# A change to a kernel

A Trainium2 kernel in raw Bass. Each change is traced through the code before it is run; then its result is given, and at the end why.

## The inputs

From the reference program:

~~~python
kernel_name = 'mk_adj_preln_d2_adj_r2_da2dc6'
_drawn_inputs = setup_inputs
def setup_inputs(seed: int=0):
    np.random.seed(seed)
    _w = jnp.asarray
    def _rec_inputs():
        import jax
        import jax.numpy as jnp
        _gk = jax.random.key(seed)
        x = -0.0002037 + 1 * jax.random.normal(jax.random.fold_in(_gk, 1), (5000, 128), jnp.float32)
        _a = jax.random.bernoulli(jax.random.fold_in(_gk, 2), 0.0004, (5000, 5000))
        _a = jnp.logical_or(_a, jnp.swapaxes(_a, -1, -2))
        _a = jnp.logical_or(_a, jnp.eye(5000, dtype=bool))
        _af = _a.astype(jnp.float32)
        adj = _af
        return (x, adj)
    x, adj = _rec_inputs()
    def _L0_gnn_setup():
        import jax, jax.numpy as jnp
        import numpy as np
        N = 5000
        F = 128
        C = 16
        AL = 0.1
        EPS = 1e-12
        key = jax.random.key(seed)
        k1, k2, k3, k4 = jax.random.split(key, 4)
        A = (jax.random.uniform(k1, (N, N)) > 0.99).astype(jnp.float32)
        x = jax.random.normal(k2, (N, F), dtype=jnp.float32)
        h0 = jax.random.normal(k3, (N, F), dtype=jnp.float32)
        labels = jax.random.randint(k4, (N,), 0, C)
        y = jax.nn.one_hot(labels, C, dtype=jnp.float32)
        return {'input': x, 'A': A, 'h0': h0, 'y': y}
    _L0_gnn_all = _L0_gnn_setup()
    _L0_gnn_in = {k: v for k, v in _L0_gnn_all.items() if k in ('h0', 'y')}
    del _L0_gnn_all
    def _L1_gnn_setup():
        import jax, jax.numpy as jnp
        import numpy as np
        N = 5000
        NFEAT = 128
        NHID = 128
        key = jax.random.key(seed)
        k1, k2, k3, k4 = jax.random.split(key, 4)
        x = jax.random.normal(k1, (N, NFEAT), dtype=jnp.float32)
        adj = jax.random.uniform(k2, (N, N), dtype=jnp.float32)
        stdv = 1.0 / np.sqrt(NHID)
        weight = jax.random.uniform(k3, (2 * NFEAT, NHID), dtype=jnp.float32, minval=-stdv, maxval=stdv)
        bias = jax.random.uniform(k4, (NHID,), dtype=jnp.float32, minval=-stdv, maxval=stdv)
        return {'x': x, 'adj': adj, 'weight': weight, 'bias': bias}
    _L1_gnn_all = _L1_gnn_setup()
    _L1_gnn_in = {k: v for k, v in _L1_gnn_all.items() if k in ('weight', 'bias')}
    del _L1_gnn_all
    return {'x': x, 'adj': adj, 'L0_gnn_h0': _L0_gnn_in['h0'], 'L0_gnn_y': _L0_gnn_in['y'], 'L1_gnn_weight': _L1_gnn_in['weight'], 'L1_gnn_bias': _L1_gnn_in['bias']}
def setup_inputs(seed=0):
    import zlib
    import numpy as np
    out = dict(_drawn_inputs(seed))
    spreads = {}
    factors = {'L1_gnn_bias': 3.172}
    for name, (base, spread) in spreads.items():
        noise = np.random.default_rng([zlib.crc32(name.encode()), seed]).standard_normal(out[name].shape)
        drawn = base * np.exp(spread * noise) if base else spread * noise
        out[name] = jnp.asarray(drawn.astype(out[name].dtype))
    for name, factor in factors.items():
        out[name] = (out[name] * factor).astype(out[name].dtype)
    return out
~~~

## The kernel

This version passes the check below. Parts that the changes do not touch are left out, as marked.

~~~python
from contextlib import ExitStack
import concourse.bass as bass
from concourse import mybir
F32 = mybir.dt.float32
F16 = mybir.dt.float16
BF16 = mybir.dt.bfloat16
F8 = mybir.dt.float8e4
U8 = mybir.dt.uint8
U32 = mybir.dt.uint32
I32 = mybir.dt.int32
ALU = mybir.AluOpType
ACT = mybir.ActivationFunctionType
AX = mybir.AxisListType
P = 128
# ... lines 15 to 17 left out
def binary_path(nc, x, adj, h0, y, weight, bias, out, unfit):
    N, F = x.shape
    C = y.shape[1]
    FULL = N // P
    REST = N - FULL * P
    TILES = FULL + 1
    SIDE = 4
    WIDE = SIDE * P
    STRIPS = TILES // SIDE
    LAST = STRIPS - 1
    CHUNK = 8
    CHUNKS = TILES // CHUNK
    HALF = CHUNK * P // 2
    BANKS = 4
# ... lines 32 to 38 left out
    SUM = 2 * F + 1
    SCALE = 4096.0
    OTHER = 2.0 ** -12
# ... lines 42 to 48 stand in the diff
        return [nodes_of(SIDE * s + a) if isinstance(s, int) else P for a in range(SIDE)]
    def wide(s):
        return sum(parts(s))
    ctx = ExitStack()
    with ctx:
        def sb(name, shape, dt=F32):
            return ctx.enter_context(nc.sbuf_tensor(name, shape, dt))
        def bank(name):
            return ctx.enter_context(nc.psum_tensor(name, [P, WIDE], F32))
        def sem(name):
            return ctx.enter_context(nc.semaphore(name))
        raw = sb("raw", [P, CHUNKS, SIDE, CHUNK * P])
        first = sb("first", [P, TILES, SUM], F16)
# ... lines 62 to 67 stand in the diff
        sums = sb("sums", [P, SIDE, SUM])
        labels = sb("labels", [P, TILES, C])
        hot = sb("hot", [P, TILES, C])
        classes = sb("classes", [P, C])
        label = sb("label", [P, TILES])
        label_t = sb("label_t", [TILES, P], BF16)
        stats = sb("stats", [P, TILES, 6])
        mean2 = sb("mean2", [P, TILES])
        variance = sb("variance", [P, TILES])
        total = sb("total", [P, SIDE])
        less_mean = sb("less_mean", [P, SIDE])
        apart = sb("apart", [P, TILES])
# ... lines 80 to 82 left out
        scaled = sb("scaled", [P, 2, WIDE])
        norm = sb("norm", [P, SIDE])
        some = sb("some", [P, TILES])
        equal = sb("equal", [P, TILES])
        some_all = sb("some_all", [P, STRIPS, TILES])
        equal_all = sb("equal_all", [P, STRIPS, TILES])
        ident = sb("ident", [P, P])
        ones = sb("ones", [P, P])
        tenth = sb("tenth", [P, 1])
        tiny = sb("tiny", [P, 1])
        ident16 = sb("ident16", [TILES, TILES], BF16)
        w = sb("w", [F, 2, F])
        b_all = sb("b_all", [P, F])
        eps = sb("eps", [P, 1])
        bad = sb("bad", [P, 4])
        real = sb("real", [P, 1])
        def support_bank(q, k):
            return turn_ps[BANKS - 1] if first_of(q) else sum_ps[k]
        kept_dram = nc.dram_tensor("kept_dram", [STRIPS, P, TILES, WIDE], U8, kind="Internal").ap()
        h0_stage = second[:, :, :].bitcast(F32)
        spare = raw[:, :, :, :].rearrange("p c a f -> p (c a f)")[:, KEPT * TILES * WIDE // 4:]
        own, own_t, support_t, partial, result = (spare[:, k * WIDE:(k + 1) * WIDE] for k in range(5))
        inner, outer = (spare[:, k * WIDE:k * WIDE + STRIPS * TILES] for k in (5, 6))
        kept_slots = raw[:, :, :, :].rearrange("p c a f -> p (c a f)").bitcast(F8)
        def kept_slot(k):
            return kept_slots[:, k * TILES * WIDE:(k + 1) * TILES * WIDE].rearrange("p (t i) -> p t i", i=WIDE)
# ... lines 109 to 115 stand in the diff
        w_loaded = sem("w_loaded")
        raw_start = sem("raw_start")
        raw_in = [sem(f"raw_in{c}") for c in range(CHUNKS)]
        spilled = [sem(f"spilled{c}") for c in range(CHUNKS)]
        kept_in = [sem(f"kept_in{k}") for k in range(KEPT)]
# ... lines 121 to 141 left out
        counted = sem("counted")
        sums_copied = sem("sums_copied")
        norm_ready = sem("norm_ready")
        x1_ready = sem("x1_ready")
        vector_steps = sem("vector_steps")
        pool_steps = sem("pool_steps")
        support_cleared = sem("support_cleared")
        own_joined = sem("own_joined")
        own_turned = sem("own_turned")
        operands = sem("operands")
        supported = sem("supported")
        product = sem("product")
        result_ready = sem("result_ready")
        stored = sem("stored")
# ... lines 156 to 158 left out
        passed = {e: sem(f"passed_{e}") for e in ("sp", "pe", "act", "v", "pool")}
# ... lines 160 to 162 left out
        def by_tile(ap):
            return ap[0:FULL * P, :].rearrange("(t p) f -> p t f", p=P)
        def over_strips(eng, body, stop=LAST):
            body(0)
            with eng.Fori(1, stop) as s:
                body(s)
# ... lines 169 to 180 stand in the diff
            if exact and isinstance(s, int) and s == LAST:
                return [(P, slice(SIDE * s, FULL), 0, SIDE - 1), (REST, slice(FULL, TILES), SIDE - 1, 1)]
            return [(P, bass.ds(s * SIDE, SIDE), 0, SIDE)]
# ... lines 184 to 193 left out
        def chunk_columns(c):
            return c * CHUNK * P, min(N, (c + 1) * CHUNK * P)
        with nc.Block() as block:
            @block.sync
            def _(sp):
                sp.dma_start(labels[:, 0:FULL, :], by_tile(y)).then_inc(y_loaded, 16)
                sp.wait_ge(constants, 2)
                sp.dma_start(labels[0:REST, FULL, :], y[FULL * P:N, :]).then_inc(y_loaded, 16)
                sp.dma_start(nodes[0:REST, FULL, :], x[FULL * P:N, :]).then_inc(x_loaded[X_PIECES - 1], 16)
                for k in range(X_PIECES):
                    lo, hi = k * PIECE, min(FULL, (k + 1) * PIECE)
                    sp.dma_start(nodes[:, lo:hi, :], x[lo * P:hi * P, :].rearrange("(t p) f -> p t f", p=P)
                                 ).then_inc(x_loaded[k], 16)
                def load(s, c):
                    lo, hi = chunk_columns(c)
                    full = sum(n == P for n in parts(s))
                    sp.dma_start(raw[:, c, 0:full, 0:hi - lo],
                                 adj[bass.ds(s * WIDE, full * P), lo:hi].rearrange("(a p) f -> p a f", p=P)
                                 ).then_inc(raw_in[c], 16)
                    if full < SIDE:
                        sp.dma_start(raw[0:REST, c, full, 0:hi - lo], adj[FULL * P:N, lo:hi]).then_inc(raw_in[c], 16)
                for cols, loaded in ((slice(0, HALF), raw_start), (slice(HALF, CHUNK * P), raw_in[0])):
                    sp.dma_start(raw[:, 0, :, cols], adj[0:WIDE, cols].rearrange("(a p) f -> p a f", p=P)
                                 ).then_inc(loaded, 16)
                for c in range(1, CHUNKS):
                    load(0, c)
                hs = h0_stage.rearrange("p t f -> p (t f)").rearrange("p (t f) -> p t f", f=F)
                sp.wait_ge(constants, CONSTANTS)
                sp.dma_start(hs[:, 0:FULL, :], by_tile(h0)).then_inc(h0_loaded, 16)
                sp.dma_start(hs[0:REST, FULL, :], h0[FULL * P:N, :]).then_inc(h0_loaded, 16)
                sp.dma_start(w[:, :, :], weight.rearrange("(k p) n -> p k n", p=F)).then_inc(w_loaded, 16)
                sp.dma_start(b_all[:, :], bias.rearrange("(o n) -> o n", o=1).to_broadcast([P, F])
                             ).then_inc(w_loaded, 16)
                def strip(s):
                    for c in range(CHUNKS):
# ... lines 229 to 234 stand in the diff
                                         .rearrange("s p t i -> p (s t) i"),
# ... lines 236 to 242 stand in the diff
                for k in range(KEPT):
                    fetch(k, k)
                sp.wait_ge(result_ready, 1)
                full = SIDE - 1
# ... lines 247 to 263 stand in the diff
                pe.wait_ge(constants, CONSTANTS)
                pe.wait_ge(labelled, 1)
                nc.tensor.transpose(turn_ps[0][0:TILES, 0:P], label[:, :], ident[:, :]).then_inc(label_turned, 1)
                pe.wait_ge(label_turn_copied, 1)
                for g in range(STRIPS):
                    if g >= SIDE:
                        pe.wait_ge(label_rows, g - SIDE + 1)
                    for a in range(SIDE):
                        t = g * SIDE + a
                        last = nc.tensor.matmul(sum_ps[g % SIDE][:, a * P:(a + 1) * P],
                                                ident16[:, t:t + 1].to_broadcast([TILES, P]), label_t[:, :],
# ... lines 275 to 278 left out
                def turn(s, j):
                    c = j // CHUNK
                    if first_of(s) and j < HALF // P:
                        if j == 0:
                            pe.wait_ge(raw_start, 16)
                    elif j % CHUNK == (HALF // P if first_of(s) and c == 0 else 0):
                        pe.wait_ge(raw_in[c], s * 16 + (16 if not isinstance(s, int) or s < LAST else 32))
                    pe.wait_ge(masked_ready, s * TILES + (j + 1))
                    col = (j % CHUNK) * P
                    for a, n in enumerate(parts(s)):
                        last = nc.tensor.transpose(turn_ps[j % BANKS][0:nodes_of(j), a * P:a * P + n],
                                                   raw[0:n, c, a, col:col + nodes_of(j)], ident[0:n, 0:n])
                    last.then_inc(turned, 1)
                def multiply(s, j):
                    pe.wait_ge(masked_ready, s * TILES + (j + 1 + BANKS))
                    if j % SIDE == 0 and isinstance(s, int) and s == 0:
                        pe.wait_ge(split, j // SIDE + 1)
                    pe.sem_inc(passed["pe"], 1)
                    for a, n in enumerate(parts(s)):
                        if j == 0 and not first_of(s):
# ... lines 299 to 305 left out
                def strip(s):
                    for j in range(TILES):
# ... lines 308 to 312 left out
                        elif j >= TILES - LAG and (not isinstance(s, int) or s < LAST):
                            turn(s + 1, j + LAG - TILES)
                        multiply(s, j)
                over_strips(pe, strip, LAST - 1)
                def turn_own(q):
                    pe.wait_ge(own_joined, q + 1)
                    pe.sem_inc(passed["pe"], 1)
                    for a in range(SIDE):
                        last = nc.tensor.transpose(turn_ps[0][:, a * P:(a + 1) * P], own[:, a * P:(a + 1) * P], ident[:, :])
                    last.then_inc(own_turned, 1)
                def multiply_own(q):
                    pe.wait_ge(operands, q * 2 + 1)
                    if not first_of(q):
                        pe.wait_ge(product_read, q)
                    pe.sem_inc(passed["pe"], 1)
                    for a in range(SIDE):
                        last = nc.tensor.matmul(turn_ps[1][:, a * F:(a + 1) * F], own_t[:, a * P:(a + 1) * P],
                                                w[:, 0, :], start=True, stop=True)
                    last.then_inc(product, 1)
                def finish(q):
                    pe.wait_ge(operands, q * 2 + 2)
                    pe.sem_inc(passed["pe"], 1)
                    for a in range(SIDE):
                        last = nc.tensor.matmul(turn_ps[2][:, a * F:(a + 1) * F], support_t[:, a * P:(a + 1) * P],
# ... lines 337 to 346 stand in the diff
                        for part in range(2):
                            last = nc.tensor.matmul(support_bank(q, k)[:, 0:wide(s)], second[:, j, part * F:(part + 1) * F],
                                                    src[:, j, 0:wide(s)],
                                                    start=j == 0 and part == 0, stop=j == TILES - 1 and part == 1)
                        if not first_of(q):
# ... lines 352 to 356 left out
                                multiply_own(q)
                    last.then_inc(supported, 1)
                    if first_of(q):
                        turn_own(q)
                        multiply_own(q)
                pe.wait_ge(w_loaded, 32)
                over_strips2(pe, strip2)
                finish(STRIPS - 1)
                pe.wait_ge(bad_ready, 1)
                nc.tensor.matmul(turn_ps[3][0:1, 0:1], bad[:, 3:4], ones[:, 0:1],
                                 start=True, stop=True).then_inc(bad_summed, 1)
            @block.scalar
            def _(act):
                act.wait_ge(constants, CONSTANTS)
                nc.scalar.activation(tiny[:, :], eps[:, :], ACT.Sqrt, bias=eps[:]).then_inc(warmed, 1)
                act.wait_ge(warmed, 1)
                act.wait_ge(label_turned, 1)
                nc.scalar.activation(label_t[:, :], turn_ps[0][0:TILES, 0:P], ACT.Copy).then_inc(label_turn_copied, 1)
                for g in range(STRIPS):
                    act.wait_ge(spread_out, g + 1)
                    nc.scalar.activation(label_row[:, g * WIDE:(g + 1) * WIDE], sum_ps[g % SIDE][:, :],
                                         ACT.Copy).then_inc(label_rows, 1)
                act.wait_ge(varied, 1)
                nc.scalar.activation(spread[:, :], variance[:, :], ACT.Sqrt, bias=eps[:],
                                     scale=1.0 / (F * SCALE ** 2)).then_inc(rooted, 1)
                def rectify(index, buffer, s, tiles, layer):
# ... lines 383 to 390 left out
                    for a in tiles:
                        k = s * SIDE + a if layer == 1 else a
                        last = nc.scalar.activation(scaled[:, buffer, a * F:(a + 1) * F], nodes[:, s * SIDE + a, :],
                                                    ACT.Relu, bias=offset[:, k:k + 1], scale=gain[:, k:k + 1])
# ... lines 395 to 399 left out
                def keep_high(index, buffer, target, s):
                    act.wait_ge(rectified, index + 1)
                    act.sem_inc(passed["act"], 1)
                    for rows, tiles, lo, n in pieces(s, target is second):
                        last = nc.scalar.activation(target[0:rows, tiles, 0:F],
# ... lines 405 to 416 left out
                def add_squares(s, tiles):
                    act.wait_ge(mean_ready, s + 1)
                    act.sem_inc(passed["act"], 1)
                    for a in tiles:
                        last = nc.scalar.activation(scaled[:, 0, a * F:(a + 1) * F], nodes[:, s * SIDE + a, :], ACT.Square,
                                                    bias=less_mean[:, a:a + 1], accum_out=variance[:, a:a + 1])
# ... lines 423 to 430 left out
                        nc.scalar.activation(sums[0:n, a, :], sum_ps[a][0:n, 0:SUM], ACT.Copy).then_inc(sums_copied, 1)
                def strip(s):
# ... lines 433 to 444 stand in the diff
                            if j == 0:
                                rectify(0, 0, 0, range(SIDE), 1)
# ... lines 447 to 454 left out
                        else:
# ... lines 456 to 461 left out
                            if j == AT_ROOT:
                                act.wait_ge(varied, s + 1)
                                nc.scalar.activation(spread[:, 0:SIDE], variance[:, 0:SIDE], ACT.Sqrt, bias=eps[:],
# ... lines 465 to 470 left out
                copy_sums(LAST, range(SIDE))
                add_up(LAST, range(SIDE))
# ... lines 473 to 478 left out
                def strip2(s, q, r, k):
                    act.wait_ge(own_turned, q + 1)
                    nc.scalar.activation(own_t[:, :], turn_ps[0][:, :], ACT.Copy, scale=1.0 / SCALE).then_inc(operands, 1)
# ... lines 482 to 486 left out
            def _(v):
                done = [0]
                def link(instruction):
                    done[0] += 1
                    instruction.then_inc(vector_steps, 1)
                    v.wait_ge(vector_steps, done[0])
                v.wait_ge(constants, CONSTANTS)
                v.wait_ge(y_loaded, 32)
                link(nc.vector.tensor_scalar(hot[:, :, :], labels[:, :, :], 1.0, None, ALU.is_equal))
                weighted = scaled[:, :, :].rearrange("p a f -> p (a f)")[:, 0:TILES * C].rearrange("p (t c) -> p t c", c=C)
                link(nc.vector.tensor_tensor(weighted, hot[:, :, :],
                                             classes[:, :].unsqueeze(1).to_broadcast([P, TILES, C]), ALU.mult))
                nc.vector.reduce_sum(label[:, :], weighted, AX.X).then_inc(labelled, 1)
                v.wait_ge(labelled, 1)
                v.sem_inc(masked_ready, BANKS)
# ... lines 502 to 515 left out
                def make_mask(s, j):
                    nc.vector.tensor_scalar(mask[:, j % MASKS, :], label_row[:, bass.ds(s * WIDE, WIDE)],
                                            label[:, j:j + 1], OTHER, ALU.is_equal, ALU.max).then_inc(mask_made, 1)
# ... lines 519 to 535 left out
                    def link(instruction):
                        step[0] += 1
                        instruction.then_inc(vector_steps, 1)
                        v.wait_ge(vector_steps, (s - 1) * LINKS + (before + step[0]))
# ... lines 540 to 568 left out
                def strip2(s, q, r, k):
# ... lines 570 to 575 left out
                    if not first_of(q):
                        v.wait_ge(result_ready, q)
                    v.wait_ge(product, q * 2 + 1)
                    each(lambda rows, tiles, lo, n: nc.vector.tensor_tensor(
                        cols(partial, rows, lo, n), cols(turn_ps[1], rows, lo, n),
                        b_all[0:rows, :].unsqueeze(1).to_broadcast([rows, n, F]), ALU.add)).then_inc(added, 1)
                    v.wait_ge(added, q * 2 + 1)
                    v.wait_ge(product, q * 2 + 2)
                    each(lambda rows, tiles, lo, n: nc.vector.tensor_tensor(
                        cols(partial, rows, lo, n), cols(partial, rows, lo, n), cols(turn_ps[2], rows, lo, n),
# ... lines 586 to 588 left out
                    if not first_of(q):
                        v.wait_ge(stored, q * 16 + 16)
                    each(lambda rows, tiles, lo, n: nc.vector.scalar_tensor_tensor(
                        out=cols(result, rows, lo, n), in0=cols(partial, rows, lo, n), scalar=0.0,
                        in1=nodes[0:rows, tiles, :], op0=ALU.max, op1=ALU.add)).then_inc(result_ready, 1)
                def check():
                    v.wait_ge(counted, STRIPS * CHUNKS + CHUNKS)
                    link(nc.vector.tensor_scalar(inner[:, :], flat(equal_all), ROUND, ROUND, ALU.add, ALU.subtract))
                    link(nc.vector.tensor_tensor(outer[:, :], flat(equal_all), inner[:, :], ALU.subtract))
                    link(nc.vector.scalar_tensor_tensor(out=inner[:, :], in0=outer[:, :], scalar=1.0 / OTHER,
                                                        in1=inner[:, :], op0=ALU.mult, op1=ALU.add))
                    link(nc.vector.tensor_tensor(outer[:, :], flat(some_all), inner[:, :], ALU.subtract))
                    link(nc.vector.reduce_sum(bad[:, 0:1], outer[:, :], AX.X))
                    zeros = weighted
                    link(nc.vector.tensor_scalar(zeros, labels[:, :, :], 0.0, None, ALU.is_equal))
                    for at, (counts, number) in enumerate(((hot[:, :, :], 1.0), (zeros, C - 1.0))):
                        link(nc.vector.reduce_sum(apart[:, :], counts, AX.X))
                        link(nc.vector.tensor_scalar(apart[:, :], apart[:, :], number, None, ALU.not_equal))
                        link(nc.vector.tensor_tensor(apart[:, FULL:TILES], apart[:, FULL:TILES], real[:, :], ALU.mult))
                        link(nc.vector.reduce_sum(bad[:, at + 1:at + 2], apart[:, :], AX.X))
                    nc.vector.reduce_sum(bad[:, 3:4], bad[:, 0:3], AX.X).then_inc(bad_ready, 1)
                over_strips2(v, strip2, check)
                v.wait_ge(bad_summed, 1)
                link(nc.vector.tensor_scalar(bad[0:1, 0:1], turn_ps[3][0:1, 0:1], 0.0, None, ALU.is_gt))
                nc.vector.tensor_copy(unfit[:, :], bad[0:1, 0:1]).then_inc(verdict, 1)
                v.wait_ge(verdict, 1)
            @block.gpsimd
            def _(pool):
                constant = [0]
                def known(instruction):
                    constant[0] += 1
                    instruction.then_inc(constants, 1)
                def then(instruction):
                    known(instruction)
                    pool.wait_ge(constants, constant[0])
                known(nc.gpsimd.memset(labels[:, FULL, :], 0.0))
                known(nc.gpsimd.memset(nodes[:, FULL, :], 0.0))
                known(nc.gpsimd.iota(classes[:, :], pattern=[[1, C]], base=0, channel_multiplier=0,
                                     allow_small_or_imprecise_dtypes=True))
                known(nc.gpsimd.memset(eps[:, :], LN_EPS / SCALE ** 2))
                then(nc.gpsimd.memset(ones[:, :], 1.0))
                then(nc.gpsimd.affine_select(out=ident[:, :], in_=ones[:, :], compare_op=ALU.is_equal, fill=0.0,
                                             base=0, pattern=[[-1, P]], channel_multiplier=1))
                known(nc.gpsimd.tensor_copy(ident16[:, :], ident[0:TILES, 0:TILES]))
                known(nc.gpsimd.memset(tenth[:, :], ALPHA))
# ... lines 634 to 639 stand in the diff
                then(nc.gpsimd.memset(first[:, 0:FULL, SUM - 1], 1.0))
                known(nc.gpsimd.tensor_copy(first[:, FULL, SUM - 1:SUM], real[:, :]))
                assert constant[0] == CONSTANTS
                pool.wait_ge(constants, CONSTANTS)
                done = [0]
                def link(instruction):
                    done[0] += 1
                    instruction.then_inc(pool_steps, 1)
                    pool.wait_ge(pool_steps, done[0])
# ... lines 649 to 653 left out
                def split_low(index, buffer, target, s):
                    pool.wait_ge(high_ready, index + 1)
                    pool.sem_inc(passed["pool"], 1)
                    for rows, tiles, lo, n in pieces(s, target is second):
                        last = nc.gpsimd.tensor_tensor(target[0:rows, tiles, F:2 * F],
                                                       buffered(buffer)[0:rows, lo:lo + n, :],
                                                       target[0:rows, tiles, 0:F], ALU.subtract)
                    last.then_inc(split, 1)
                def centre(k):
# ... lines 663 to 665 left out
                    link(nc.gpsimd.tensor_tensor(buffered(k % 2), nodes[:, tiles, :],
                                                 gain[:, tiles].unsqueeze(2).to_broadcast([P, SIDE, F]), ALU.mult))
# ... lines 668 to 684 left out
                def put_counts(s, c):
                    pool.wait_ge(masked_ready, s * TILES + ((c + 1) * CHUNK + BANKS))
# ... lines 687 to 694 left out
                    def link(instruction):
                        step[0] += 1
                        instruction.then_inc(pool_steps, 1)
                        if first_of(s):
                            pool.wait_ge(pool_steps, before + step[0])
                        else:
                            pool.wait_ge(pool_steps, (s - 1) * LINKS + (before + STARTED + step[0]))
                        pool.sem_inc(passed["pool"], 1)
                    return link
                def residual(s, link):
                    pool.wait_ge(norm_ready, s + 1)
                    pool.sem_inc(passed["pool"], 1)
                    tiles = bass.ds(s * SIDE, SIDE)
                    link(nc.gpsimd.tensor_tensor(buffered(1), sums[:, :, 0:F], sums[:, :, F:2 * F], ALU.add))
                    link(nc.gpsimd.tensor_tensor(buffered(1), buffered(1),
                                                 norm[:, :].unsqueeze(2).to_broadcast([P, SIDE, F]), ALU.mult))
                    nc.gpsimd.tensor_tensor(nodes[:, tiles, :], nodes[:, tiles, :], buffered(1),
                                            ALU.add).then_inc(x1_ready, 1)
                def strip(s):
                    link = linker(s)
                    put_counts(s, 0)
                    if not first_of(s):
# ... lines 717 to 722 left out
                    if not first_of(s):
# ... lines 724 to 726 left out
                residual(LAST, link)
                split_low(2 * STRIPS - 1, 0, second, LAST)
                def strip2(s, q, r, k):
                    if first_of(q):
                        pool.wait_ge(split, 2 * STRIPS)
                        pool.sem_inc(passed["pool"], 1)
                        nc.gpsimd.memset(support_t[:, wide(LAST):WIDE], 0.0).then_inc(support_cleared, 1)
                        pool.wait_ge(support_cleared, 1)
                    else:
                        pool.wait_ge(own_turned, q)
                    pool.sem_inc(passed["pool"], 1)
                    tiles = bass.ds(s * SIDE, SIDE)
                    nc.gpsimd.tensor_tensor(own.rearrange("p (a f) -> p a f", f=F), second[:, tiles, 0:F], second[:, tiles, F:2 * F],
                                            ALU.add).then_inc(own_joined, 1)
                over_strips2(pool, strip2)
def general_path(nc, x, adj, h0, y, weight, bias, out, guard):
    N, F = x.shape
    C = y.shape[1]
    FULL = N // P
    REST = N - FULL * P
    TILES = FULL + 1
# ... lines 748 to 750 left out
    def rows(k):
        return P if k < FULL else REST
    ctx = ExitStack()
    with ctx:
        def sb(name, shape):
            return ctx.enter_context(nc.sbuf_tensor("g_" + name, shape, F32))
        def bank(name):
            return ctx.enter_context(nc.psum_tensor("g_" + name, [P, GROUP * P], F32))
        def sem(name):
            return ctx.enter_context(nc.semaphore("g_" + name))
        raw = sb("raw", [P, N])
# ... lines 762 to 764 left out
        labels = sb("labels", [P, TILES, C])
# ... lines 766 to 769 left out
        stats = sb("stats", [P, TILES, 6])
# ... lines 771 to 780 left out
        support_t = sb("support_t", [F, P])
        w = sb("w", [F, 2, F])
        b_row = sb("b_row", [1, F])
        ones = sb("ones", [P, P])
# ... lines 785 to 808 left out
        result_ready = sem("result_ready")
        stored = sem("stored")
# ... lines 811 to 815 left out
        def by_tile(ap):
            return ap[0:FULL * P, :].rearrange("(t p) f -> p t f", p=P)
        with nc.Block() as block:
            @block.gpsimd
            def _(pool):
                with guard(pool):
                    nc.gpsimd.memset(ones[:], 1.0).then_inc(constants, 1)
# ... lines 823 to 829 left out
            def _(sp):
                with guard(sp):
                    for whole, part in ((nodes, x), (start, h0), (labels, y)):
                        sp.dma_start(whole[:, 0:FULL, :], by_tile(part)).then_inc(loaded, 16)
                        sp.dma_start(whole[0:REST, FULL, :], part[FULL * P:N, :]).then_inc(loaded, 16)
                    sp.dma_start(w[:, :, :], weight.rearrange("(k p) n -> p k n", p=F)).then_inc(loaded, 16)
                    sp.dma_start(b_row[:, :], bias.rearrange("(o n) -> o n", o=1)).then_inc(loaded, 16)
                    for layer in range(2):
                        def load(t, n):
                            sp.wait_ge(turned, (t + layer * TILES) * GROUPS + 1)
                            sp.dma_start(raw[0:n, :], adj[bass.ds(t * P, n), :]).then_inc(raw_loaded, 16)
                        over_tiles(sp, load)
                    sp.wait_ge(result_ready, TILES)
                    sp.dma_start(by_tile(out), nodes[:, 0:FULL, :]).then_inc(stored, 16)
                    sp.dma_start(out[FULL * P:N, :], nodes[0:REST, FULL, :]).then_inc(stored, 16)
                    sp.wait_ge(stored, 32)
            @block.tensor
            def _(pe):
                with guard(pe):
# ... lines 849 to 861 left out
                    for layer in range(2):
                        pe.wait_ge(hidden_ready, TILES * (layer + 1))
                        def tile(t, n):
                            at = t + layer * TILES
                            pe.wait_ge(raw_loaded, at * 16 + 16)
                            def turn(g):
                                pe.wait_ge(ready, at * GROUPS + (g + 1))
# ... lines 869 to 879 left out
                            pe.wait_ge(tile_done, at + 1)
                            for g in range(GROUPS):
                                if g + 1 < GROUPS:
                                    turn(g + 1)
                                pe.wait_ge(ready, at * GROUPS + (g + 1 + SLOTS))
# ... lines 885 to 909 left out
            def _(act):
                with guard(act):
                    act.wait_ge(constants, 5)
                    for layer in range(2):
                        act.wait_ge(moments_ready, layer + 1)
                        nc.scalar.activation(spread[:], variance[:], ACT.Sqrt,
                                             bias=eps[:]).then_inc(spread_ready, 1)
            @block.vector
            def _(v):
                with guard(v):
                    done = [0]
                    def looped(body):
                        per_tile = [0]
                        before = done[0]
                        def one(t, n):
                            step = [0]
                            def link(instruction):
                                step[0] += 1
                                instruction.then_inc(vector_steps, 1)
                                v.wait_ge(vector_steps, t * per_tile[0] + (before + step[0]))
# ... lines 930 to 932 left out
                            def link(instruction):
                                step[0] += 1
                                instruction.then_inc(vector_steps, 1)
                                v.wait_ge(vector_steps, before + step[0])
# ... lines 937 to 944 left out
                        def link(instruction):
                            done[0] += 1
                            instruction.then_inc(vector_steps, 1)
                            v.wait_ge(vector_steps, done[0])
# ... lines 949 to 975 left out
                    for g in range(GROUPS):
                        v.wait_ge(label_turned, g + 1)
                        cols = sum(rows(g * GROUP + b) for b in range(GROUP))
                        nc.vector.tensor_copy(labels_t[:, g * GROUP * P:g * GROUP * P + cols],
                                              adj_ps[g % SLOTS][0:C, 0:cols]).then_inc(label_copied, 1)
                    v.sem_inc(ready, SLOTS)
                    v.sem_inc(tile_done, 1)
                    for layer in range(2):
                        def tile(t, n, link):
                            at = t + layer * TILES
                            if layer == 1:
                                nc.vector.tensor_copy(own[0:n, :], hidden[0:n, t, :]).then_inc(operands_ready, 1)
                            for g in range(GROUPS):
                                v.wait_ge(turned, at * GROUPS + (g + 2))
                                v.wait_ge(summed, at * GROUPS + (g + 1))
# ... lines 991 to 1008 left out
                            v.wait_ge(summed, at * GROUPS + (GROUPS + SLOTS))
                            if layer == 0:
# ... lines 1011 to 1019 left out
                                v.wait_ge(tile_done, at + 2)
                            else:
                                v.wait_ge(tile_summed, t + 1)
                                link(nc.vector.tensor_copy(own_t[:, 0:n], own_ps[:, 0:n]))
                                nc.vector.tensor_copy(support_t[:, 0:n], sum_ps[0:F, 0:n]).then_inc(operands_ready, 1)
                                v.wait_ge(product, t + 1)
                                nc.vector.scalar_tensor_tensor(out=nodes[0:n, t, :], in0=out_ps[0:n, 0:F], scalar=0.0,
                                                               in1=nodes[0:n, t, :], op0=ALU.max,
                                                               op1=ALU.add).then_inc(result_ready, 1)
                                v.wait_ge(result_ready, t + 1)
# ... lines 1030 to 1055 left out
~~~

## The check

Each version is built for the chip and then run in the instruction-level simulator with its race detector on. The run must end, and the outputs must be finite and agree with the reference within bounds. A version can fail by a data race, a semaphore race, a deadlock, NaN or inf, wrong values, a read of memory that it has not written, or a refusal by the build. The simulator fills memory that was never written with NaN and refuses most reads of bytes that still belong to an earlier tile.

## Change 1, to the kernel above

~~~diff
--- before.py
+++ after.py
@@ -42,7 +42,8 @@
     ROUND = 1.5 * 2.0 ** 23
     X_PIECES = 4
     PIECE = TILES // X_PIECES
-    KEPT = 3
+    KEPT = 2
+    ROUNDS = (LAST - 1) // KEPT
     def nodes_of(t):
         return P if t < FULL else REST
     def parts(s):
@@ -62,6 +63,7 @@
         second = sb("second", [P, TILES, 2 * F], F16)
         nodes = sb("nodes", [P, TILES, F])
         kept = sb("kept", [P, TILES, WIDE], F8)
+        kept_last = sb("kept_last", [P, TILES, WIDE], F8)
         label_row = sb("label_row", [P, TILES * P], BF16)
         mask = sb("mask", [P, MASKS, WIDE], BF16)
         masked = sb("masked", [P, SLOTS, WIDE], F8)
@@ -109,7 +111,7 @@
         turn_ps = [bank(f"turn_ps{i}") for i in range(BANKS)]
         sum_ps = [bank(f"sum_ps{i}") for i in range(SIDE)]
         constants = sem("constants")
-        CONSTANTS = 16
+        CONSTANTS = 17
         y_loaded = sem("y_loaded")
         x_loaded = [sem(f"x_loaded{k}") for k in range(X_PIECES)]
         h0_loaded = sem("h0_loaded")
@@ -169,12 +171,13 @@
             for s in range(stop, STRIPS):
                 body(s)
         def over_strips2(eng, body, after_first=None):
-            body(LAST, 0, 0, SIDE - 1)
+            body(LAST, 0, 0, KEPT + 1)
             if after_first:
                 after_first()
-            with eng.Fori(0, LAST // KEPT) as r:
+            body(LAST - 1, 1, 0, KEPT)
+            with eng.Fori(0, ROUNDS) as r:
                 for k in range(KEPT):
-                    body(r * KEPT + k, r * KEPT + (k + 1), r, k)
+                    body(r * KEPT + k, r * KEPT + (k + 2), r, k)
         def first_of(s):
             return isinstance(s, int) and s == 0
         def pieces(s, exact):
@@ -229,6 +232,7 @@
                         sp.wait_ge(turned, s * TILES + (c + 1) * CHUNK)
                         if not isinstance(s, int) or s < LAST:
                             load(s + 1, c)
+                        if not isinstance(s, int) or s < LAST - 1:
                             sp.wait_ge(kept_ready, s * TILES + (c + 1) * CHUNK)
                             sp.sem_inc(passed["sp"], 1)
                             sp.dma_start(kept_dram[bass.ds(s, 1), :, c * CHUNK:(c + 1) * CHUNK, :]
@@ -236,7 +240,7 @@
                                          kept[:, c * CHUNK:(c + 1) * CHUNK, :].bitcast(U8)).then_inc(spilled[c], 16)
                 over_strips(sp, strip, LAST - 1)
                 for c in range(CHUNKS):
-                    sp.wait_ge(spilled[c], 16 * LAST)
+                    sp.wait_ge(spilled[c], 16 * (LAST - 1))
                 def fetch(s, k):
                     sp.dma_start(kept_slot(k).bitcast(U8), kept_dram[bass.ds(s, 1), :, :, :].rearrange("s p t i -> p (s t) i")
                                  ).then_inc(kept_in[k], 16)
@@ -247,17 +251,21 @@
                 sp.dma_start(out[LAST * WIDE:FULL * P, :].rearrange("(a p) f -> p a f", p=P),
                              result[:, 0:full * F].rearrange("p (a f) -> p a f", f=F)).then_inc(stored, 16)
                 sp.dma_start(out[FULL * P:N, :], result[0:REST, full * F:SIDE * F]).then_inc(stored, 16)
+                def store(s):
+                    sp.dma_start(out[bass.ds(s * WIDE, WIDE), :].rearrange("(a p) f -> p a f", p=P),
+                                 result[:, :].rearrange("p (a f) -> p a f", f=F)).then_inc(stored, 16)
+                sp.wait_ge(result_ready, 2)
+                store(LAST - 1)
                 def again(r, more):
                     for k in range(KEPT):
                         s = r * KEPT + k
-                        sp.wait_ge(result_ready, s + 2)
-                        sp.dma_start(out[bass.ds(s * WIDE, WIDE), :].rearrange("(a p) f -> p a f", p=P),
-                                     result[:, :].rearrange("p (a f) -> p a f", f=F)).then_inc(stored, 16)
+                        sp.wait_ge(result_ready, s + 3)
+                        store(s)
                         if more:
                             fetch(s + KEPT, k)
-                with sp.Fori(0, LAST // KEPT - 1) as r:
+                with sp.Fori(0, ROUNDS - 1) as r:
                     again(r, True)
-                again(LAST // KEPT - 1, False)
+                again(ROUNDS - 1, False)
                 sp.wait_ge(stored, 16 * (LAST + 2))
             @block.tensor
             def _(pe):
@@ -337,10 +345,10 @@
                                                 w[:, 1, :], start=True, stop=True)
                     last.then_inc(product, 1)
                 def strip2(s, q, r, k):
-                    if not first_of(q):
+                    if not isinstance(q, int):
                         pe.wait_ge(kept_in[k], r * 16 + 16)
                         pe.sem_inc(passed["pe"], 1)
-                    src = kept if first_of(q) else kept_slot(k)
+                    src = kept_last if first_of(q) else kept if isinstance(q, int) else kept_slot(k)
                     for j in range(TILES):
                         if first_of(q) and j % SIDE == 0:
                             pe.wait_ge(split, STRIPS + j // SIDE + 1)
@@ -433,12 +441,13 @@
                     for j in range(TILES):
                         if j % CHUNK == 0:
                             act.wait_ge(counted, s * CHUNKS + (j // CHUNK + 1))
-                            if not first_of(s):
+                            if not first_of(s) and not (isinstance(s, int) and s == LAST):
                                 act.wait_ge(spilled[j // CHUNK], s * 16)
                         act.wait_ge(turned, s * TILES + (j + 1))
                         act.sem_inc(passed["act"], 1)
                         r = nodes_of(j)
-                        nc.scalar.activation(kept[0:r, j, 0:wide(s)], turn_ps[j % BANKS][0:r, 0:wide(s)].bitcast(U32),
+                        target = kept_last if isinstance(s, int) and s == LAST else kept
+                        nc.scalar.activation(target[0:r, j, 0:wide(s)], turn_ps[j % BANKS][0:r, 0:wide(s)].bitcast(U32),
                                              ACT.Sign, accum_out=some[0:r, j:j + 1],
                                              saturate=False).then_inc(kept_ready, 1)
                         if first_of(s):
@@ -634,6 +643,7 @@
                 known(nc.gpsimd.memset(some[:, :], 0.0))
                 known(nc.gpsimd.memset(equal[:, :], 0.0))
                 known(nc.gpsimd.memset(kept[:, FULL, :], 0.0))
+                known(nc.gpsimd.memset(kept_last[:, FULL, :], 0.0))
                 known(nc.gpsimd.memset(second[:, FULL, :], 0.0))
                 then(nc.gpsimd.memset(real[:, :], 0.0))
                 known(nc.gpsimd.memset(real[0:REST, :], 1.0))
~~~

### Trace

1. The diff, in order.
- `KEPT` 3 to 2, with new `ROUNDS = (LAST - 1) // KEPT`; this moves the start of `spare`, and the length of `kept_in`.
- New SBUF tensor `kept_last`, [P, TILES, WIDE] F8.
- `CONSTANTS` 16 to 17.
- `over_strips2`: strip 9, then strip 8 as a static second body, then a loop with q starting at 2.
- SP strip: the spill to `kept_dram` only for s below `LAST - 1`; the final `spilled` wait is `16 * (LAST - 1)`.
- SP stores: `store(s)`, an extra store of strip 8, `result_ready` waits and loop bounds.
- PE `strip2`: `kept_in` wait skipped for integer q; `src` picks one of three buffers.
- ACT strip: the `spilled` wait skipped at LAST; the Sign output goes to `kept_last` at LAST.
- Pool: a memset of `kept_last[:, FULL, :]`.

2. Constants. N = 5000 and P = 128 give FULL = 39, REST = 8, TILES = 40. With SIDE = 4: WIDE = 512, STRIPS = 10, LAST = 9. CHUNK = 8 gives CHUNKS = 5, and HALF = 512. KEPT = 2 gives ROUNDS = 4. Each kept slot is 40 * 512 = 20480 bytes.

3. Does the strip order cover everything once? Static bodies: (9, q0) and (8, q1). In the loop r = 0 gives s 0, 1 with q 2, 3; r = 2 gives s 4, 5 with q 6, 7; r = 3 gives s 6, 7 with q 8, 9. Ten strips and ten q values, and `finish(STRIPS - 1)` is q = 9. The coverage is complete.

4. Do the output counts agree? Strip 9 makes two DMAs, `stored` = 32. Strip 8 waits `result_ready` 2 and brings `stored` to 48. The Vector wait before writing `result` is `q * 16 + 16`: 32 at q = 1, 48 at q = 2, 160 at q = 9. In `again`, strip s has q = s + 2, so its result is number s + 3, as waited. The end has 2 + 1 + 8 = 11 DMAs, 176 = `16 * (LAST + 2)`. No mismatch there.

5. Do the fetches agree? The initial pair fetches strips 0 and 1, giving each `kept_in[k]` 16. Rounds r = 0, 1, 2 with `more` fetch r * 2 + k + 2, up to strip 7. PE waits `r * 16 + 16`: 16, 32, 48, 64. A slot is refetched only after `result_ready` s + 3, which follows the product that used it. The refetch is ordered by that wait.

6. Can ACT overwrite `kept` early, or strip 8 be lost? Spills cover strips 0 to 7, so each `spilled[c]` ends at 128. At s = 8 ACT waits `spilled >= 8 * 16` = 128, before overwriting strip 7. At s = 9 it writes `kept_last`, so strip 8 remains in `kept`, and no spill need precede that write. SP's final wait is 16 * 8 = 128. The count closes.

7. Are all read bytes of `kept_last` written? Rows of tiles 0 to 38 get columns 0 to `wide(9)` = 3 * 128 + 8 = 392 from ACT. Tile 39 gets rows 0 to 7 from ACT and the others from the Pool memset, which covers all 128 rows. PE reads `src[:, j, 0:wide(s)]`, 392 columns. The memset is one more `known`, so 16 + 1 = 17. For strip 8 `wide` is 512 and `kept` has its 512 columns, with the tile-39 zero rows from its own memset. Its producer is an ACT strip before strip 9, while PE's q = 0 body first waits on `split` above STRIPS. Some hidden ACT lines belong to that chain; nothing printed contradicts it.

8. Do banks or the moved `spare` collide? For q = 1, k = 2 selects `sum_ps[2]`; the loop uses `sum_ps[0]` and `sum_ps[1]`. Strip 9 uses `turn_ps[3]` through `first_of(q)`. `spare` now starts at byte 2 * 20480 = 40960 of `raw`; views 0 to 6 end before 40960 + 7 * 2048 = 55296, inside the 81920 bytes and clear of slots 0 and 1. Pool writes `own` only after `split` reaches 2 * STRIPS. These accesses are in bounds.

9. Does the new 20480-byte tensor fit? Nothing shrinks: `raw` keeps its shape although fewer slots are carved from it. The printed allocations, in bytes per partition:
- `raw` 5 * 4 * 1024 * 4 = 81920.
- `first` 40 * 257 * 2 = 20560; running 102480.
- `second` 40 * 256 * 2 = 20480; running 122960.
- `nodes` 40 * 128 * 4 = 20480; running 143440.
- `kept` 20480; running 163920.
- `kept_last` 20480; running 184400.
- `label_row` 5120 * 2 = 10240; running 194640.
- `sums` 4 * 257 * 4 = 4112; running 198752.
- `labels` and `hot`, 2560 each; running 203872.
- `scaled` 2 * 512 * 4 = 4096; running 207968.
- `some_all` and `equal_all`, 1600 each; running 211168.
- `w` 1024, `b_all` 512, `ident` 512, `ones` 512; running 213728.
- `stats` 960, `label_t` 256; running 214944.
`mask` and `masked` add MASKS * 1024 and SLOTS * 512, at least 1536 more, for at least 216480. Smaller tensors are still uncounted.

10. What is the limit? The Trainium skill's page "SBUF — State Buffer" gives 224 KiB per partition on trn2, less 16 KiB for the DMA descriptor scratch, leaving about 208 KiB = 212992 bytes. The lower bound of 216480 is more than 3400 bytes over. The tensors are all entered on one `ExitStack` and live together, so none can share space. Without `kept_last` the same lower bound is 196000, which fits with room for the unprinted sizes. So the passing version is consistent with this limit.

11. Could the scratch be available? Pool starts no DMA in the printed lines, but no printed line gives the carveout up. If all 229376 bytes were free, 216480 plus modest ring depths might fit. That is the one uncertainty.

12. Weighing. The semaphore counts, strip order, slots and zero rows all close. The space total is the fault met first, since allocation precedes any run: at least 216480 bytes against about 208 KiB. The forecast is a refusal by the build for lack of SBUF.

Verdict before the run: the build refuses it (chance of passing: 17 in 100).

### Result

The version was refused by the build.

~~~text
AssertionError: ran out of SBUF while allocating tensor stats (dt.float32[128, 40, 6]); need 960B, have 224B (base=229120, top=229344)
  line 1063, in kernel: program(nc, *args, out)
  line 1046, in program: binary_path(nc, x, adj, h0, y, weight, bias, out, unfit)
  line 76, in binary_path: stats = sb("stats", [P, TILES, 6])
  line 56, in sb: return ctx.enter_context(nc.sbuf_tensor(name, shape, dt))
~~~

## Trying a fix

Step 9 found it: the 20480-byte `kept_last` makes the tensors outgrow a partition. Step 10's 212992 was too low: `top=229344` is the allocator's. At `base=229120`, `stats` needs 960B and has 224B. A repair must place `kept_last` in bytes already allocated.

~~~diff
--- before.py
+++ after.py
@@ -59,10 +59,10 @@
         def sem(name):
             return ctx.enter_context(nc.semaphore(name))
-        raw = sb("raw", [P, CHUNKS, SIDE, CHUNK * P])
+        raw_rows = sb("raw", [P, SIDE, CHUNKS, CHUNK * P])
+        raw = raw_rows[:, :, :, :].rearrange("p a c f -> p c a f")
         first = sb("first", [P, TILES, SUM], F16)
         second = sb("second", [P, TILES, 2 * F], F16)
         nodes = sb("nodes", [P, TILES, F])
         kept = sb("kept", [P, TILES, WIDE], F8)
-        kept_last = sb("kept_last", [P, TILES, WIDE], F8)
         label_row = sb("label_row", [P, TILES * P], BF16)
         mask = sb("mask", [P, MASKS, WIDE], BF16)
@@ -103,14 +103,15 @@
         kept_dram = nc.dram_tensor("kept_dram", [STRIPS, P, TILES, WIDE], U8, kind="Internal").ap()
         h0_stage = second[:, :, :].bitcast(F32)
-        spare = raw[:, :, :, :].rearrange("p c a f -> p (c a f)")[:, KEPT * TILES * WIDE // 4:]
+        spare = raw_rows[:, :, :, :].rearrange("p a c f -> p (a c f)")[:, KEPT * TILES * WIDE // 4:]
         own, own_t, support_t, partial, result = (spare[:, k * WIDE:(k + 1) * WIDE] for k in range(5))
         inner, outer = (spare[:, k * WIDE:k * WIDE + STRIPS * TILES] for k in (5, 6))
-        kept_slots = raw[:, :, :, :].rearrange("p c a f -> p (c a f)").bitcast(F8)
+        kept_slots = raw_rows[:, :, :, :].rearrange("p a c f -> p (a c f)").bitcast(F8)
         def kept_slot(k):
             return kept_slots[:, k * TILES * WIDE:(k + 1) * TILES * WIDE].rearrange("p (t i) -> p t i", i=WIDE)
+        kept_last = kept_slot(SIDE - 1)
         turn_ps = [bank(f"turn_ps{i}") for i in range(BANKS)]
         sum_ps = [bank(f"sum_ps{i}") for i in range(SIDE)]
         constants = sem("constants")
-        CONSTANTS = 17
+        CONSTANTS = 16
         y_loaded = sem("y_loaded")
         x_loaded = [sem(f"x_loaded{k}") for k in range(X_PIECES)]
@@ -354,6 +355,7 @@
                             pe.wait_ge(split, STRIPS + j // SIDE + 1)
                         for part in range(2):
-                            last = nc.tensor.matmul(support_bank(q, k)[:, 0:wide(s)], second[:, j, part * F:(part + 1) * F],
-                                                    src[:, j, 0:wide(s)],
+                            last = nc.tensor.matmul(support_bank(q, k)[:, 0:wide(s)],
+                                                    second[0:nodes_of(j), j, part * F:(part + 1) * F],
+                                                    src[0:nodes_of(j), j, 0:wide(s)],
                                                     start=j == 0 and part == 0, stop=j == TILES - 1 and part == 1)
                         if not first_of(q):
@@ -644,5 +646,4 @@
                 known(nc.gpsimd.memset(equal[:, :], 0.0))
                 known(nc.gpsimd.memset(kept[:, FULL, :], 0.0))
-                known(nc.gpsimd.memset(kept_last[:, FULL, :], 0.0))
                 known(nc.gpsimd.memset(second[:, FULL, :], 0.0))
                 then(nc.gpsimd.memset(real[:, :], 0.0))
~~~

The space returns to the passing total. With the side outermost in `raw`, tile j of `kept_last` covers exactly the 512 bytes of side 3 that its transpose read, and ACT waits on `turned` first. Slots and `spare` end at 55296, below 61440. Tile 39 is now read on 8 rows only, so its memset and count go. The risks are the permuted view, left-out readers of `raw` or `kept`, and faults of the new order that the refusal hid. Chance of passing: 77 in 100.

The patched version passed the check.

The run confirms that the patch cures the fault for the check (no chip run); it adds no order and keeps the change. The matmul row limit was not tested alone. Four texts need correcting. "A repair must place `kept_last` in bytes already allocated" is too strict: freeing enough bytes elsewhere would also answer the refusal. "Step 10's 212992 was too low" is unproven: `top` is an address, and where allocation starts is not shown. "exactly the 512 bytes": tile 39's transposes read 32. "`spare` end at 55296": its seven views end by 55296, but the slice `spare` itself runs to 81920, over the bytes of `kept_last`.

## Why change 1 failed

The rule is that `sb` gives every tensor its own bytes until the `ExitStack` closes, as the code and the refusal show. Lowering `KEPT` frees none of them, because the slots are views of `raw`, which keeps its shape. Before the change one `kept` served all ten strips, and without a second such tensor the rest fitted.

On a chip. The build refuses this version, so no program exists and nothing reaches a chip.

The trace in hindsight. The forecast was right. Steps 9 and 10 decided it: the lower bound of 216480 B, which holds on a recount with the smallest `mask` and `masked`, against about 208 KiB. The refusal does not settle step 10's limit: it prints a top address, and whether the base already includes the 16 KiB scratch stays open. Step 11's thought that the tensors might still fit is answered by the refusal at `stats`. The refused version never ran, so steps 3 to 8 were not tested on it. The patched version keeps the strip order and the `spilled`, `stored`, `kept_in` and `result_ready` counts of steps 3 to 6, and its pass agrees with them. It drops the memset and the count of 17 in step 7.

To carry over. When a change adds a large SBUF tensor and carves fewer views from an existing one, sum the allocated tensors rather than the views: a view that disappears frees no space unless the tensor beneath it shrinks or the new tensor is placed in bytes of it that no remaining view needs at that time, once their earlier readers are done.
